# Rescheduling of the set-up work (splits of B and C, modulation tables) across the first units of pass one

A Trainium2 kernel in raw Bass, reviewed for correctness before it was run.

## The reference

~~~python
import numpy as np
import jax
import jax.numpy as jnp
def _softmax(x, axis=-1):
    return jax.nn.softmax(x, axis=axis)
def _gelu(x):
    return jax.nn.gelu(x, approximate=True)
def _silu(x):
    return jax.nn.silu(x)
def _sigmoid(x):
    return jax.nn.sigmoid(x)
def _layernorm(x, axis=-1, eps=1e-05):
    m = jnp.mean(x, axis=axis, keepdims=True)
    v = jnp.var(x, axis=axis, keepdims=True)
    return (x - m) / jnp.sqrt(v + eps)
def _scatter_add(tgt, idx, src, axis=0):
    return tgt.at[idx].add(src)
def _segment_sum(src, seg, n):
    return jax.ops.segment_sum(src, seg, n)
kernel_name = 'mk_adaln_d1_jaxref_r4_bd4b18'
def setup_inputs(seed: int=0):
    np.random.seed(seed)
    _w = jnp.asarray
    def _L0_attn_setup():
        import jax, jax.numpy as jnp
        import numpy as np
        LN_EPS = 1e-05
        key = jax.random.key(seed)
        ks = jax.random.split(key, 4)
        B_, S, D = (32, 256, 256)
        return {'x': jax.random.normal(ks[0], (B_, S, D), dtype=jnp.float32), 'A': jax.random.normal(ks[1], (D, D), dtype=jnp.float32) * 0.01, 'B': jax.random.normal(ks[2], (D, D), dtype=jnp.float32) * 0.01, 'C': jax.random.normal(ks[3], (D, D), dtype=jnp.float32) * 0.01, 'gamma': jnp.ones((D,), dtype=jnp.float32), 'beta': jnp.zeros((D,), dtype=jnp.float32)}
    _L0_attn_in = _L0_attn_setup()
    def _L0_ffn_setup():
        import jax, jax.numpy as jnp
        import numpy as np
        from jax import lax
        T, B, I, M, O = (64, 64, 256, 256, 256)
        def _xavier(key, shape):
            fan_out, fan_in = shape
            limit = float(np.sqrt(6.0 / (fan_in + fan_out)))
            return jax.random.uniform(key, shape, jnp.float32, -limit, limit)
        key = jax.random.key(seed)
        ks = jax.random.split(key, 9)
        x = jax.random.normal(ks[0], (T, B, I), jnp.float32)
        return {'x': x, 'wf': _xavier(ks[1], (M, I)), 'uf': _xavier(ks[2], (M, M)), 'bf': jnp.zeros((M,), jnp.float32), 'wi': _xavier(ks[3], (M, I)), 'ui': _xavier(ks[4], (M, M)), 'bi': jnp.zeros((M,), jnp.float32), 'wc': _xavier(ks[5], (M, I)), 'uc': _xavier(ks[6], (M, M)), 'bc': jnp.zeros((M,), jnp.float32), 'wo': _xavier(ks[7], (O, I)), 'uo': _xavier(ks[8], (O, M)), 'bo': jnp.zeros((O,), jnp.float32), 'in_c': jnp.zeros((M,), jnp.float32)}
    _L0_ffn_in = _L0_ffn_setup()
    _L0_c = _w((lambda *s: np.random.randn(*s).astype(np.float32) * 0.05)(8, 256))
    _L0_wmod = _w((lambda *s: np.random.randn(*s).astype(np.float32) * 0.05)(256, 6 * 256) * 256 ** (-0.5))
    _d = {'L0_attn_x': _L0_attn_in['x'], 'L0_attn_A': _L0_attn_in['A'], 'L0_attn_B': _L0_attn_in['B'], 'L0_attn_C': _L0_attn_in['C'], 'L0_attn_gamma': _L0_attn_in['gamma'], 'L0_attn_beta': _L0_attn_in['beta'], 'L0_ffn_wf': _L0_ffn_in['wf'], 'L0_ffn_uf': _L0_ffn_in['uf'], 'L0_ffn_bf': _L0_ffn_in['bf'], 'L0_ffn_wi': _L0_ffn_in['wi'], 'L0_ffn_ui': _L0_ffn_in['ui'], 'L0_ffn_bi': _L0_ffn_in['bi'], 'L0_ffn_wc': _L0_ffn_in['wc'], 'L0_ffn_uc': _L0_ffn_in['uc'], 'L0_ffn_bc': _L0_ffn_in['bc'], 'L0_ffn_wo': _L0_ffn_in['wo'], 'L0_ffn_uo': _L0_ffn_in['uo'], 'L0_ffn_bo': _L0_ffn_in['bo'], 'L0_ffn_in_c': _L0_ffn_in['in_c'], 'L0_c': _L0_c, 'L0_wmod': _L0_wmod}
    _x0 = _d['L0_attn_x']
    _d['L0_attn_x'] = jax.random.normal(jax.random.fold_in(jax.random.key(seed), 1), (8, 1024, 256), dtype=_x0.dtype)
    del _x0
    return _d
def reference(L0_attn_x, L0_attn_A, L0_attn_B, L0_attn_C, L0_attn_gamma, L0_attn_beta, L0_ffn_wf, L0_ffn_uf, L0_ffn_bf, L0_ffn_wi, L0_ffn_ui, L0_ffn_bi, L0_ffn_wc, L0_ffn_uc, L0_ffn_bc, L0_ffn_wo, L0_ffn_uo, L0_ffn_bo, L0_ffn_in_c, L0_c, L0_wmod):
    def _L0_attn_ref(x, A, B, C, gamma, beta):
        import jax, jax.numpy as jnp
        import numpy as np
        LN_EPS = 1e-05
        batch, seq_len, d = x.shape
        xb = jnp.einsum('bsd,ed->sbe', x, B)
        def step(h, xb_t):
            h = jnp.tanh(h @ A.T + xb_t)
            y = h @ C.T
            return (h, y)
        h0 = jnp.zeros((batch, d), dtype=x.dtype)
        _, ys = jax.lax.scan(step, h0, xb)
        out = jnp.transpose(ys, (1, 0, 2)) + x
        mu = jnp.mean(out, axis=-1, keepdims=True)
        var = jnp.mean(jnp.square(out - mu), axis=-1, keepdims=True)
        return (out - mu) * jax.lax.rsqrt(var + LN_EPS) * gamma + beta
    def _L0_ffn_ref(x, wf, uf, bf, wi, ui, bi, wc, uc, bc, wo, uo, bo, in_c):
        import jax, jax.numpy as jnp
        import numpy as np
        from jax import lax
        T, B, I, M, O = (64, 64, 256, 256, 256)
        def _xavier(key, shape):
            fan_out, fan_in = shape
            limit = float(np.sqrt(6.0 / (fan_in + fan_out)))
            return jax.random.uniform(key, shape, jnp.float32, -limit, limit)
        batch = x.shape[1]
        c0 = jnp.broadcast_to(in_c, (batch, in_c.shape[0]))
        def step(c, xt):
            ft = jax.nn.sigmoid(xt @ wf.T + c @ uf.T + bf)
            it = jax.nn.sigmoid(xt @ wi.T + c @ ui.T + bi)
            gt = jnp.tanh(xt @ wc.T + c @ uc.T + bc)
            c = ft * c + it * gt
            return (c, None)
        c_final, _ = lax.scan(step, c0, x)
        h = jnp.tanh(jnp.einsum('tbi,oi->tbo', x, wo) + c_final @ uo.T + bo)
        return h
    x = L0_attn_x
    mod = (_silu(L0_c) @ L0_wmod).reshape(L0_c.shape[0], 6, 1, -1)
    sa, ca, ga, sb, cb, gb = (mod[:, 0], mod[:, 1], mod[:, 2], mod[:, 3], mod[:, 4], mod[:, 5])
    ga = (2 * (ga >= 0) - 1) * jnp.maximum(jnp.abs(ga), 0.25)
    gb = (2 * (gb >= 0) - 1) * jnp.maximum(jnp.abs(gb), 0.25)
    h = _layernorm(x, axis=-1) * (1 + ca) + sa
    x = x + ga * _L0_attn_ref(h, L0_attn_A, L0_attn_B, L0_attn_C, L0_attn_gamma, L0_attn_beta)
    h = _layernorm(x, axis=-1) * (1 + cb) + sb
    x = x + gb * _L0_ffn_ref(h, L0_ffn_wf, L0_ffn_uf, L0_ffn_bf, L0_ffn_wi, L0_ffn_ui, L0_ffn_bi, L0_ffn_wc, L0_ffn_uc, L0_ffn_bc, L0_ffn_wo, L0_ffn_uo, L0_ffn_bo, L0_ffn_in_c)
    return x
_drawn_inputs = setup_inputs
def setup_inputs(seed=0):
    import zlib
    import numpy as np
    out = dict(_drawn_inputs(seed))
    spreads = {'L0_attn_gamma': (1.0, 0.2),
     'L0_attn_beta': (0.0, 0.36),
     'L0_ffn_bf': (0.0, 0.8),
     'L0_ffn_bi': (0.0, 0.8),
     'L0_ffn_bc': (0.0, 0.657),
     'L0_ffn_bo': (0.0, 0.489),
     'L0_ffn_in_c': (0.0, 0.8)}
    factors = {'L0_attn_A': 8.0,
     'L0_attn_B': 8.0,
     'L0_attn_C': 8.0,
     'L0_ffn_wf': 2.867,
     'L0_ffn_uf': 5.144,
     'L0_ffn_ui': 4.082}
    for name, (base, spread) in spreads.items():
        noise = np.random.default_rng([zlib.crc32(name.encode()), seed]).standard_normal(out[name].shape)
        drawn = base * np.exp(spread * noise) if base else spread * noise
        out[name] = jnp.asarray(drawn.astype(out[name].dtype))
    for name, factor in factors.items():
        out[name] = (out[name] * factor).astype(out[name].dtype)
    return out
~~~

## The kernel before

This version passed the check below.

Parts that the change does not touch are left out, as marked.

~~~python
import concourse.bass as bass
from concourse import mybir
from contextlib import ExitStack
class At:
    def __init__(self, i, c):
        self.i, self.c = i, c
    def lin(self, k, c0=0):
        c = k * self.c + c0
        return c if isinstance(self.i, int) else self.i * (2 * k) + c
    def half(self, k, back, c0=0):
        c = k * ((self.c - back) // 2) + c0
        return c if isinstance(self.i, int) else self.i * k + c
def adaln_kernel(nc, x, A, B, C, gamma, beta, wf, uf, bf, wi, ui, bi, wc, uc, bc, wo, uo, bo, in_c, cond, wmod, out):
    f32 = mybir.dt.float32
    f32r = mybir.dt.float32r
    i32 = mybir.dt.int32
    ALU = mybir.AluOpType
    ACT = mybir.ActivationFunctionType
    AX = mybir.AxisListType
    P = 128
    NB, S, D = x.shape
    K = P // NB
    L = S // K
    H = D // P
    SKIP = 8
    PAIRS = L // 2
    SP0 = SKIP // 2
    RP1 = PAIRS - SP0
    W = 2 * D
    GROUP = 8
    NG = PAIRS // GROUP
    GC = 2 * GROUP * K
    RING = 2 * GROUP
    EPS = 1e-5
    TOL = 2.0 ** -18
# ... lines 36 to 38 left out
    TAIL = G0 + PAIRS
    CS = G0 - 1
    R1LAG = 6
    UNITS1 = PAIRS + 4
    RAW = 8
    LATE = ["wf", "wi", "wc", "uf", "ui", "uc", "wo", "uo"]
    LOADS = {1: ["B", "A", "wmod", "C"], 2: ["affine"], 3: ["wf"], 4: ["wi"], 5: ["wc"], 6: ["bias"]}
# ... lines 46 to 48 left out
    h_park = nc.dram_tensor("h_park", [PAIRS, P, W], f32, kind="Internal").ap()
    ctx = ExitStack()
    with ctx:
        def sb(name, shape, dt=f32):
            return ctx.enter_context(nc.sbuf_tensor(name, shape, dt))
        def sem(name):
            return ctx.enter_context(nc.semaphore(name))
# ... lines 56 to 59 left out
        AT = sb("AT", [P, H, D])
        uoT = sb("uoT", [P, H, D])
        SPLIT = ["C", "wf", "wi", "wc", "uf", "ui", "uc", "wo"]
# ... lines 63 to 67 left out
        sbt = sb("sbt", [P, D])
        gbT = sb("gbT", [P, H, NB])
        bias = sb("bias", [P, 4, H])
        c0 = sb("c0", [P, H])
        c0hi = sb("c0hi", [P, H], f32r)
        c0lo = sb("c0lo", [P, H], f32r)
        state = sb("state", [P, PAIRS * W])
        hi = sb("hi", [P, 2, H, NB, GC], f32r)
        lo = sb("lo", [P, 2, H, NB, GC], f32r)
        xin = sb("xin", [P, 2, W])
        htok = sb("htok", [P, 2, W])
# ... lines 79 to 107 left out
        EARLY = ["B", "A", "C"]
        NAMES = EARLY + LATE
# ... lines 110 to 117 left out
        beta_b = state[:, at + D:at + 2 * D]
        cn = state[0:NB, at + W:at + W + D]
        csig = state[0:NB, at + W + D:at + 2 * W]
        at += 2 * W
        scT = state[:, at:at + H * NB].rearrange("p (k b) -> p k b", k=H)
        scE = state[:, at + D:at + D + H * P].rearrange("p (k b n) -> p k b n", k=H, b=NB)
        at += W
        ga = state[:, at:at + D]
        gmag = state[:, at + D:at + 2 * D]
        gs = state[:, at + 2 * D:at + 2 * D + H * NB].rearrange("p (k b) -> p k b", k=H)
        gm = state[:, at + 3 * D:at + 3 * D + H * NB].rearrange("p (k b) -> p k b", k=H)
        def bank(name):
            return ctx.enter_context(nc.psum_tensor(name, [P, 512], f32))
        psR, psC, psT, psF, psI, psG, psW, psO = (bank(n) for n in (
            "psR", "psC", "psT", "psF", "psI", "psG", "psW", "psO"))
        psB = psW
        BANK = dict(zip(NAMES, (psI, psG, psI, psG, psO, psI, psG, psO, psI, psG, psO)))
# ... lines 135 to 171 left out
        q_mod = sem("q_mod")
        q_tab = sem("q_tab")
        q_tables = sem("q_tables")
        a_x = [sem(f"a_xin{i}") for i in range(2)]
# ... lines 176 to 241 left out
        of_start = [*q_w.values(), *q_wm, q_cond, q_affine, q_bias, q_wT, q_whi, q_wcopy, q_wlo, q_sig, q_silu, q_scTp,
                    q_scT, q_mod, q_tab, q_tables, *a_x, a_stats, a_mv, a_ve, a_rstd, a_tmp, a_h, *a_park, a_T, a_hT,
                    a_hl, a_sc, a_B, a_xb, a_r, a_pre, a_tanh, a_end]
        of_middle = [*s_x, *s_h, s_r, s_pre, s_tanh, s_hsh, s_hsl, s_skip, s_C, s_y, s_stA, s_mvA, s_veA, s_rA, s_tmpA,
# ... lines 246 to 278 left out
        def tposed(m):
            return psT[:, m * 2 * P:(m + 1) * 2 * P].rearrange("p (t b k) -> p t b k", t=2, b=NB)
        def ring(buf, v, ref, back, m):
            g, p = (ref - back) // GROUP, v.lin(1, -back - GROUP * ((ref - back) // GROUP))
# ... lines 283 to 347 left out
                    clear(of_start)
                if ref == TAIL + 4:
                    clear(of_middle)
            left = sp.alloc_register("rounds_sp")
            sp.reg_mov(left, K)
            with sp.Fori(0, left) as r:
                sp.dma_start(cn, cond).then_inc(q_cond, 16)
                sp.dma_start(wm[0], wmod_v[:, :, 0:W]).then_inc(q_wm[0], 16)
                walk(sp, RUNS1, unit1)
                sp.wait_ge(a_park[0], 16 * (PAIRS // 2))
                sp.wait_ge(a_park[1], 16 * (PAIRS // 2))
                sp.wait_ge(a_T, PAIRS)
                walk(sp, RUNS2, unit2)
                sp.wait_ge(s_out, 16 * PAIRS)
                sp.wait_ge(k_flag, 1)
                sp.reg_mov(left, sp.value_load(again[0:1, 0:1], min_val=0, max_val=K))
                sp.wait_ge(r_over, r * 4 + 4)
                apart(sp)
                clear(of_end)
                sp.sem_inc(r_next, 1)
        @block.gpsimd
        def _(pool):
            pool.memset(ident[:, :], 0.0).then_inc(q_ident, 1)
            pool.wait_ge(q_ident, 1)
            pool.affine_select(out=ident[:, :], in_=ident[:, :], compare_op=ALU.not_equal, fill=1.0, base=0,
                               pattern=[[-1, P]], channel_multiplier=1).then_inc(q_ident, 1)
            pool.memset(mhalf[:, :], -0.5).then_inc(q_ident, 1)
            pool.memset(ones[:, :], 1.0).then_inc(q_ident, 1)
            pool.memset(epst[:, :], EPS).then_inc(q_ident, 1)
            pool.memset(h_skip[:, :], 0.0).then_inc(q_ident, 1)
            pool.wait_ge(q_ident, 6)
            def weight(name):
                if name in whi:
                    pool.wait_ge(q_wcopy, nth_split(name) + 1)
                    pool.wait_ge(q_whi, NAMES.index(name) + 1)
                    pool.tensor_tensor(wlo[name][:, :, :], whole(name), whi[name][:, :, :].bitcast(f32),
                                       ALU.subtract).then_inc(q_wlo, 1)
            def unit1(v, ref):
                if ref == 1:
                    weight("B")
                if has(ref, 1, PAIRS):
                    pool.wait_ge(a_mv, v.lin(2))
                    pool.tensor_tensor(ve[:, :], mv[:, :, 1], epst[:, :], ALU.add).then_inc(a_ve, 1)
                    pool.wait_ge(a_ve, v.lin(1))
                    pool.tensor_tensor(rstd[:, :], ve[:, :], mhalf[:, :], ALU.pow).then_inc(a_rstd, 1)
                    if ref == 1:
                        pool.wait_ge(q_tab, 2)
                    for tt in range(2):
                        pool.wait_ge(a_sc, v.lin(2, tt - 1))
                        h = htok[:, (ref - 1) % 2, tt * D:(tt + 1) * D]
                        pool.tensor_tensor(h, h, sa, ALU.add).then_inc(a_h, 1)
                if ref == 2:
                    weight("C")
            def state_low(v, tt):
                pool.wait_ge(s_hsh, v.lin(2, -2 * CS + tt + 1))
                pool.tensor_tensor(hs_lo[:, tt, :, :], hs[:, tt, :, :], hs_hi[:, tt, :, :].bitcast(f32),
                                   ALU.subtract).then_inc(s_hsl, 1)
            def unit2(v, ref):
                if has(ref, 3, PAIRS):
                    pool.wait_ge(s_scB, v.lin(2, -4))
                    h2 = h2tok[:, :].rearrange("p (t d) -> p t d", t=2)
                    pool.tensor_tensor(h2, h2, sbt[:, :].rearrange("p (o d) -> p o d", o=1).broadcast_to([P, 2, D]),
                                       ALU.add).then_inc(s_h2, 1)
                if has(ref, G0 + 1, PAIRS):
                    pool.wait_ge(s_i, v.lin(2, -2 * G0))
                    pool.wait_ge(s_g, v.lin(2, -2 * G0))
                    pool.tensor_tensor(gi[:, :, :], gi[:, :, :], gg[:, :, :], ALU.mult).then_inc(s_ig, 1)
                if has(ref, CS, PAIRS - CS):
                    state_low(v, 0)
                if has(ref, 1, PAIRS):
                    pool.wait_ge(s_x[(ref - 1) % 2], v.half(16, 1, 16))
                    xg = xin[:, (ref - 1) % 2, :].rearrange("p (t d) -> p t d", t=2)
                    pool.tensor_tensor(xg, xg, gab[:, :].rearrange("p (o d) -> p o d", o=1).broadcast_to([P, 2, D]),
                                       ALU.add).then_inc(s_xg, 1)
                if has(ref, 2, PAIRS):
                    pool.wait_ge(s_mvB, v.lin(2, -2))
                    if ref >= 3:
                        pool.wait_ge(s_rA, v.lin(1, -1))
                    pool.tensor_tensor(ve[:, :], mvb[:, :, 1], epst[:, :], ALU.add).then_inc(s_veB, 1)
                    pool.wait_ge(s_veB, v.lin(1, -1))
                    pool.tensor_tensor(rstdb[:, :], ve[:, :], mhalf[:, :], ALU.pow).then_inc(s_rB, 1)
                if has(ref, 1, PAIRS):
                    pool.wait_ge(s_mvA, v.lin(2))
                    if ref >= 2:
                        pool.wait_ge(s_rB, v.lin(1, -1))
                    pool.tensor_tensor(ve[:, :], mv[:, :, 1], epst[:, :], ALU.add).then_inc(s_veA, 1)
                    pool.wait_ge(s_veA, v.lin(1))
                    pool.tensor_tensor(rstd[:, :], ve[:, :], mhalf[:, :], ALU.pow).then_inc(s_rA, 1)
                if has(ref, CS, PAIRS - CS):
                    state_low(v, 1)
                if 1 <= ref <= len(LATE):
                    weight(LATE[ref - 1])
                if has(ref, O0, PAIRS):
                    pool.wait_ge(s_ot, v.lin(1, -O0 + 1))
                    for m in range(H):
                        o4 = ow_of(ref)[:, m * GC:(m + 1) * GC].rearrange("p (t b k) -> p t b k", t=2, b=NB)
                        g4 = gbT[:, m:m + 1, :].rearrange("p o (b k) -> p o b k", k=1).broadcast_to([P, 2, NB, K])
                        pool.tensor_tensor(o4, o4, g4, ALU.mult).then_inc(s_ob, 1)
            def body():
                walk(pool, RUNS1, unit1)
                pool.wait_ge(q_tab, 16)
                walk(pool, RUNS2, unit2)
            rounds(pool, body, "pool")
        @block.scalar
        def _(act):
            act.wait_ge(q_ident, 6)
            act.activation(cnt[:, :], ones[:, :], ACT.Sigmoid).then_inc(q_table, 1)
            act.wait_ge(q_table, 1)
            def weight(name):
                act.wait_ge(q_wT, NAMES.index(name) + 1)
                if name in whi:
                    if name in LATE[2:]:
                        act.wait_ge(q_wlo, LATE.index(name) + 1)
                    act.activation(whole(name), BANK[name][:, :].rearrange("p (k d) -> p k d", k=H), ACT.Copy).then_inc(q_wcopy, 1)
                dst = {"A": AT, "uo": uoT}.get(name)
                dst = whi[name] if dst is None else dst
                act.activation(dst[:, :, :], BANK[name][:, :].rearrange("p (k d) -> p k d", k=H), ACT.Copy).then_inc(q_whi, 1)
            def prepare():
                act.wait_ge(q_cond, 16)
                act.activation(csig, cn, ACT.Sigmoid).then_inc(q_sig, 1)
                weight("B")
                weight("A")
            def tanhs(sem_in, sem_out, v, tt, back, apart):
                if not apart:
                    act.wait_ge(sem_in, v.lin(4, -4 * back + 2 * tt + H))
                    act.activation(hs[:, tt, :, :], pre[:, :].rearrange("p (m n) -> p m n", m=H), ACT.Tanh).then_inc(sem_out, H)
                    return
                for m in range(H):
                    act.wait_ge(sem_in, v.lin(4, -4 * back + 2 * tt + m + 1))
                    act.activation(hs[:, tt, m, :], pre[:, m * P:(m + 1) * P], ACT.Tanh).then_inc(sem_out, 1)
            def unit1(v, ref):
                rec = has(ref, R1LAG, RP1)
                if rec:
                    tanhs(a_pre, a_tanh, v, 0, R1LAG, True)
                if has(ref, 3, PAIRS):
                    act.wait_ge(a_T, v.lin(1, -2))
                    if ref >= 5:
                        act.wait_ge(a_B, v.lin(1, -4))
                    act.activation(hmT_hi[:, (ref - 3) % 2, :], (psT, psC)[(ref - 3) % 2][:, :], ACT.Copy).then_inc(a_hT, 1)
                if rec:
                    tanhs(a_pre, a_tanh, v, 1, R1LAG, True)
                if has(ref, 4, PAIRS):
                    act.wait_ge(a_B, v.lin(1, -3))
                    act.activation(row(pair1(v, ref, 4), 1), psB[:, :], ACT.Copy).then_inc(a_xb, 1)
                if has(ref, 1, PAIRS):
                    act.wait_ge(a_rstd, v.lin(1))
                    for tt in range(2):
                        act.wait_ge(a_tmp, v.lin(2, tt - 1))
                        h = htok[:, (ref - 1) % 2, tt * D:(tt + 1) * D]
                        act.activation(h, h, ACT.Copy, scale=rstd[:, tt:tt + 1]).then_inc(a_sc, 1)
                if ref == 1:
                    weight("C")
            def state_of(v, ref, tt):
                if ref > CS:
                    act.wait_ge(s_hsl, v.lin(2, -2 * CS + tt - 1))
                if ref < G0:
                    for m in range(H):
                        act.wait_ge(s_r, v.lin(4, 2 * tt + m + 1))
                        act.activation(hs[:, tt, m, :], (psR, psF)[m][:, 0:P], ACT.Tanh).then_inc(s_tanh, 1)
                else:
                    tanhs(s_pre, s_tanh, v, tt, G0, False)
                if ref >= CS:
                    act.wait_ge(s_tanh, v.lin(4, 2 * tt + 2))
                    if ref > CS:
                        act.wait_ge(s_C, v.lin(1))
                    act.activation(hs_hi[:, tt, :, :], hs[:, tt, :, :], ACT.Copy).then_inc(s_hsh, 1)
            def unit2(v, ref):
                if 1 <= ref <= len(LATE):
                    weight(LATE[ref - 1])
                if has(ref, 0, PAIRS):
                    state_of(v, ref, 0)
                if has(ref, G0 + 1, PAIRS) and pos(ref - 1) < GROUP - 1:
                    act.wait_ge(s_c, v.lin(1, -G0))
                    act.activation(chi[:, :, :], cst[:, :, :], ACT.Copy).then_inc(s_chi, 1)
                if has(ref, 3, PAIRS):
                    act.wait_ge(s_T, v.lin(1, -2))
                    for m in range(H):
                        act.activation(ring(hi, v, ref, 3, m), tposed(m), ACT.Copy).then_inc(s_hi, 1)
                if has(ref, 0, PAIRS):
                    state_of(v, ref, 1)
                if has(ref, O0, PAIRS) and pos(ref) == 0:
                    act.wait_ge(s_U, (ref - O0) // GROUP + 1)
                    if ref > O0:
                        act.wait_ge(s_ws, 2 * (ref - O0))
                    for m in range(H):
                        act.activation(uvec[:, m, :], psC[:, m * GC:(m + 1) * GC], ACT.Identity,
                                       bias=bias[:, 3, m:m + 1]).then_inc(s_u, 1)
                if has(ref, 2, PAIRS):
                    act.wait_ge(s_rB, v.lin(1, -1))
# ... lines 537 to 553 left out
                prepare()
                walk(act, RUNS1, unit1)
                act.wait_ge(q_bias, 16 * 5)
                walk(act, RUNS2, unit2)
            rounds(act, body, "act")
        @block.vector
        def _(dve):
            dve.wait_ge(q_ident, 6)
            n_tab = [0]
            def halfw(t, tt):
                return t[:, tt * D:(tt + 1) * D]
            def tab(ins):
                n_tab[0] += 1
                ins.then_inc(q_tab, 1)
            def tabs_done():
                dve.wait_ge(q_tab, n_tab[0])
            def prepare():
                dve.wait_ge(q_sig, 1)
                dve.tensor_tensor(csig, cn, csig, ALU.mult).then_inc(q_silu, 1)
                dve.wait_ge(q_scTp, 1)
                dve.tensor_copy(scT, psR[:, 0:H * NB].rearrange("p (k b) -> p k b", k=H)).then_inc(q_scT, 1)
                dve.tensor_copy(scE, psR[:, 0:H * NB].rearrange("p (k b o) -> p k b o", k=H, o=1)
                                .broadcast_to([P, H, NB, K])).then_inc(q_scT, 1)
                dve.wait_ge(a_x[0], 16)
                for tt in range(2):
                    dve.bn_stats(st[:, tt, :], halfw(xin[:, 0, :], tt)).then_inc(a_stats, 1)
                dve.wait_ge(q_mod, 1)
                tab(dve.tensor_scalar(ca1, psC[:, D:W], 1.0, None, ALU.add))
                tab(dve.tensor_copy(sa, psC[:, 0:D]))
                tabs_done()
            def tables():
                dve.wait_ge(q_mod, 4)
                tab(dve.tensor_copy(sbt[:, :], psO[:, D:W]))
                tab(dve.tensor_scalar(cb1[:, :], psF[:, 0:D], 1.0, None, ALU.add))
                gbp = psR[:, D:D + H * NB].rearrange("p (k b) -> p k b", k=H)
                for src, up, down in ((psO[:, 0:D], ga, gmag), (gbp, gs, gm)):
                    tab(dve.tensor_scalar(up, src, 0.25, None, ALU.max))
                    tab(dve.tensor_scalar(down, src, -0.25, None, ALU.min))
                tabs_done()
                for src, up, down in ((psO[:, 0:D], ga, gmag), (gbp, gs, gm)):
                    tab(dve.scalar_tensor_tensor(up, src, 0.0, up, ALU.is_ge, ALU.mult))
                    tab(dve.scalar_tensor_tensor(down, src, 0.0, down, ALU.is_lt, ALU.mult))
                tabs_done()
                tab(dve.tensor_tensor(ga, ga, gmag, ALU.add))
                tab(dve.tensor_tensor(gbT[:, :, :], gs, gm, ALU.add))
                tabs_done()
                dve.wait_ge(q_affine, 16 * 2)
                tab(dve.tensor_tensor(gag[:, :], ga, gamma_b, ALU.mult))
                tab(dve.tensor_tensor(gab[:, :], ga, beta_b, ALU.mult))
                tabs_done()
            def initial():
                dve.wait_ge(q_bias, 16 * 5)
                tab(dve.tensor_copy(c0hi[:, :], c0[:, :]))
                tabs_done()
                dve.tensor_tensor(c0lo[:, :], c0[:, :], c0hi[:, :].bitcast(f32), ALU.subtract).then_inc(q_tables, 1)
            def adds(sem_in, sem_out, v, tt, back, p, apart):
                if not apart:
                    dve.wait_ge(sem_in, v.lin(4, -4 * back + 2 * tt + H))
                    xb = row(p, 1).rearrange("p (m t n) -> p m t n", m=H, t=2)[:, :, tt, :]
                    dve.tensor_tensor(pre[:, :].rearrange("p (m n) -> p m n", m=H),
                                      psR[:, 0:D].rearrange("p (m n) -> p m n", m=H), xb, ALU.add).then_inc(sem_out, H)
                    return
                for m in range(H):
                    dve.wait_ge(sem_in, v.lin(4, -4 * back + 2 * tt + m + 1))
                    xb = row(p, 1, m * 2 * P + tt * P, P)
                    dve.tensor_tensor(pre[:, m * P:(m + 1) * P], (psR, psF)[m][:, 0:P], xb, ALU.add).then_inc(sem_out, 1)
            def unit1(v, ref):
                rec, norm = has(ref, R1LAG, RP1), has(ref, 1, PAIRS)
                src, dst = xin[:, (ref - 1) % 2, :], htok[:, (ref - 1) % 2, :]
                def count(tt):
                    if has(ref, 1, PAIRS - 1):
                        if tt == 0:
                            dve.wait_ge(a_x[ref % 2], v.half(16, 0, 16))
                            dve.wait_ge(a_mv, v.lin(2))
                            apart(dve)
                        dve.bn_stats(st[:, tt, :], halfw(xin[:, ref % 2, :], tt)).then_inc(a_stats, 1)
                if rec:
                    dve.wait_ge(a_xb, v.lin(1, 1 - R1LAG))
                    adds(a_r, a_pre, v, 0, R1LAG, v.lin(1, SP0 - R1LAG), True)
                if norm:
                    dve.wait_ge(a_stats, v.lin(2))
                    if ref >= 2:
                        dve.wait_ge(a_ve, v.lin(1, -1))
                    apart(dve)
                    for tt in range(2):
                        dve.bn_aggr(mv[:, tt, :], st[:, tt, :]).then_inc(a_mv, 1)
                    if ref >= 3:
                        dve.wait_ge(a_T, v.lin(1, -2))
                        dve.wait_ge(a_park[(ref - 1) % 2], v.half(16, 1))
                    for tt in range(2):
                        dve.wait_ge(a_mv, v.lin(2, tt - 1))
                        dve.scalar_tensor_tensor(halfw(dst, tt), halfw(src, tt), mv[:, tt, 0:1], ca1,
                                                 ALU.subtract, ALU.mult).then_inc(a_tmp, 1)
                if rec:
                    adds(a_r, a_pre, v, 1, R1LAG, v.lin(1, SP0 - R1LAG), True)
                if has(ref, 3, PAIRS):
                    dve.wait_ge(a_hT, v.lin(1, -2))
                    dve.tensor_tensor(hmT_lo[:, (ref - 3) % 2, :], (psT, psC)[(ref - 3) % 2][:, :], hmT_hi[:, (ref - 3) % 2, :].bitcast(f32),
                                      ALU.subtract).then_inc(a_hl, 1)
                count(0)
                count(1)
                if ref == 3:
                    tables()
            def unit2(v, ref):
                rec, post, outp = has(ref, 0, PAIRS), has(ref, 1, PAIRS), has(ref, O0, PAIRS)
                bk = (ref - 1) % 2
                if rec:
                    if ref >= G0:
                        adds(s_r, s_pre, v, 0, 0, v.lin(1), False)
                if has(ref, G0 + 1, PAIRS):
                    dve.wait_ge(s_fc, v.lin(1, -G0))
                    dve.wait_ge(s_ig, v.lin(1, -G0))
                    dve.tensor_tensor(cst[:, :, :], gf[:, :, :], gi[:, :, :], ALU.add).then_inc(s_c, 1)
                if post:
                    dve.wait_ge(s_C, v.lin(1))
                    dve.wait_ge(s_h[bk], v.half(16, 1, 16))
                    dve.tensor_tensor(y, psC[:, :], htok[:, bk, :], ALU.add).then_inc(s_y, 1)
                if has(ref, G0 + 1, PAIRS) and pos(ref - 1) < GROUP - 1:
                    dve.wait_ge(s_c, v.lin(1, -G0))
                    dve.wait_ge(s_chi, v.lin(1, -G0 - grp(ref - 1)))
                    dve.tensor_tensor(clo[:, :, :], cst[:, :, :], chi[:, :, :].bitcast(f32), ALU.subtract).then_inc(s_clo, 1)
                if has(ref, 2, PAIRS):
                    dve.wait_ge(s_stB, v.lin(2, -2))
                    if ref >= 3:
                        dve.wait_ge(s_veB, v.lin(1, -2))
                    apart(dve)
                    for tt in range(2):
                        dve.bn_aggr(mvb[:, tt, :], stb[:, tt, :]).then_inc(s_mvB, 1)
                if post:
                    dve.wait_ge(s_y, v.lin(1))
                    apart(dve)
                    for tt in range(2):
                        dve.bn_stats(st[:, tt, :], halfw(y, tt)).then_inc(s_stA, 1)
                if has(ref, 2, PAIRS):
                    if ref >= 3:
                        dve.wait_ge(s_T, v.lin(1, -2))
                    for tt in range(2):
                        dve.wait_ge(s_mvB, v.lin(2, tt - 3))
                        dve.scalar_tensor_tensor(halfw(h2tok, tt), row(v.lin(1, -2), 1, tt * D, D), mvb[:, tt, 0:1],
                                                 cb1[:, :], ALU.subtract, ALU.mult).then_inc(s_tmpB, 1)
                if post:
# ... lines 695 to 725 left out
                if outp:
# ... lines 727 to 734 left out
                    for m in range(H):
                        dve.tensor_tensor(
                            ow_of(ref)[:, m * GC:(m + 1) * GC].rearrange("p (t b k) -> p b t k", t=2, b=NB),
                            psW_of(ref)[:, m * GC:(m + 1) * GC].rearrange("p (b t k) -> p b t k", b=NB, t=2),
                            uvec[:, m:m + 1, bass.ds(p * (2 * K), 2 * K)].rearrange("p o (t k) -> p o t k", t=2)
                            .broadcast_to([P, NB, 2, K]),
                            ALU.add).then_inc(s_ws, 1)
                back = back_of(ref)
# ... lines 743 to 765 left out
                if ref == TAIL - 1:
                    dve.wait_ge(k_sum, 1)
                    dve.tensor_scalar(miss[:, :], psR[0:1, 0:1], P * D - 0.5, float(K), ALU.is_lt, ALU.mult).then_inc(k_diff, 1)
                    dve.wait_ge(k_diff, 5)
                    dve.tensor_copy(again[:, :], miss[:, :]).then_inc(k_flag, 1)
            def body():
# ... lines 772 to 777 left out
                dve.wait_ge(a_end, 2)
                to = hs[:, 1, :, :].rearrange("p m (b k) -> p (m b) k", b=NB)
                dve.tensor_copy(to[:, :, 1:K], h_end[:, :].rearrange("p (m k) -> p m k", k=K)[:, :, 0:K - 1]).then_inc(a_end, 1)
                dve.memset(to[:, :, 0:1], 0.0).then_inc(a_end, 1)
# ... lines 782 to 785 left out
        def _(pe):
            pe.wait_ge(q_ident, 6)
            def table(j, ps):
# ... lines 789 to 792 left out
                last.then_inc(q_mod, 1)
            def weight(name):
                pe.wait_ge(q_w[name], 16)
                n, last, split = place(name)
                if last is None and BANK[name] is psO:
                    pe.wait_ge(q_tab, 14)
                if last is not None:
                    pe.wait_ge(q_whi, last + 1)
# ... lines 801 to 807 left out
            def prepare():
                pe.wait_ge(q_silu, 1)
                for k in range(H):
                    last = pe.transpose(psR[:, k * NB:(k + 1) * NB], csig[:, k * P:(k + 1) * P], ident[0:NB, 0:NB])
                last.then_inc(q_scTp, 1)
                pe.wait_ge(q_scT, 2)
                table(0, psC)
                weight("B")
                weight("A")
            def tables():
                table(1, psO)
                table(2, psF)
                for m in range(H):
                    for k in range(H):
                        last = pe.matmul(psR[:, D + m * NB:D + (m + 1) * NB], wm[2][:, k, D + m * P:D + (m + 1) * P],
                                         scT[:, k, :], start=(k == 0), stop=(k == H - 1))
                last.then_inc(q_mod, 1)
            def recur(sem_in, sem_free, sem_out, v, tt, back, first, apart, xb=None):
                for k in range(H):
                    if not first:
                        pe.wait_ge(sem_in, v.lin(4, -4 * back + 2 * tt - 1 + k))
                    for m in range(H):
                        if k == 0 and m == 1 and apart and not first:
                            pe.wait_ge(sem_free, v.lin(4, -4 * back + 2 * tt))
                        ps = (psR, psF)[m][:, 0:P] if apart else psR[:, m * P:(m + 1) * P]
                        ins = pe.matmul(ps, AT[:, k, m * P:(m + 1) * P], hs[:, 1 - tt, k, :],
                                        start=(k == 0 and (apart or m == 0)),
                                        stop=(k == H - 1 and (apart or m == H - 1) and xb is None), skip_group_check=True)
                        if k == H - 1 and xb is not None:
                            ins = pe.matmul(ps, ident[:, :], xb(m), start=False, stop=True, skip_group_check=True)
                        if k == H - 1 and apart:
                            ins.then_inc(sem_out, 1)
                if not apart:
                    ins.then_inc(sem_out, H)
            def unit1(v, ref):
                rec = has(ref, R1LAG, RP1)
                if rec:
                    if ref == R1LAG:
                        pe.wait_ge(a_end, 1)
                        pe.wait_ge(q_whi, 2)
                    recur(a_tanh, a_pre, a_r, v, 0, R1LAG, ref == R1LAG, True)
                def times_b(back, first, end):
                    if not has(ref, back, PAIRS):
                        return
                    if first == 0:
                        if ref == back:
                            pe.wait_ge(q_whi, 1)
                            pe.wait_ge(q_wlo, 1)
                        else:
                            pe.wait_ge(a_xb, v.lin(1, -back))
                        pe.wait_ge(a_hT, v.lin(1, 1 - back))
                        pe.wait_ge(a_hl, v.lin(1, 1 - back))
                    for n in range(first, end):
                        m, k = n // (3 * H), n // 3 % H
                        w, h = ((whi, hmT_hi), (whi, hmT_lo), (wlo, hmT_hi))[n % 3]
                        last = pe.matmul(psB[:, m * 2 * P:(m + 1) * 2 * P], w["B"][:, k, m * P:(m + 1) * P],
                                         h[:, (ref - back) % 2, k * 2 * P:(k + 1) * 2 * P],
                                         start=(n % (3 * H) == 0), stop=(n % (3 * H) == 3 * H - 1))
                    if end == 3 * H * H:
                        last.then_inc(a_B, 1)
                times_b(4, 0, 8)
                if rec:
                    recur(a_tanh, a_pre, a_r, v, 1, R1LAG, False, True)
                times_b(4, 8, 3 * H * H)
                if has(ref, 2, PAIRS):
                    if ref >= 4:
                        pe.wait_ge(a_hT, v.lin(1, -3))
                        pe.wait_ge(a_hl, v.lin(1, -3))
                    for tt in range(2):
                        pe.wait_ge(a_h, v.lin(2, tt - 3))
                        for m in range(H):
                            last = pe.transpose((psT, psC)[ref % 2][:, m * 2 * P + tt * P:m * 2 * P + (tt + 1) * P],
                                                htok[:, ref % 2, tt * D + m * P:tt * D + (m + 1) * P], ident[:, :])
                    last.then_inc(a_T, 1)
                if ref == 0:
                    tables()
                if ref == 1:
                    weight("C")
            def split3(ps, name, xhi, xlo, start, stop):
                n = 0
                for m in range(H):
                    for k in range(H):
                        for w, xx in ((whi, xhi), (whi, xlo), (wlo, xhi)):
                            n += 1
                            last = pe.matmul(ps[:, m * GC:(m + 1) * GC], w[name][:, k, m * P:(m + 1) * P], xx(k),
                                             start=(start and n == 1), stop=(stop and n == 6 * H), skip_group_check=True)
                return last
            def unit2(v, ref):
                rec, gates = has(ref, 0, PAIRS), has(ref, G0, PAIRS)
                g, b = grp(ref), v.lin(1, -G0 - GROUP * grp(ref))
                def project(tt, back):
                    if ref - back < CS:
                        pe.wait_ge(s_tanh, v.lin(4, -4 * back + 2 * tt + 2))
                        for k in range(H):
                            last = pe.matmul(psC[:, tt * D:(tt + 1) * D], hs[:, tt, k, :], whole("C")[:, k, :],
                                             start=(k == 0), stop=(k == H - 1))
                        return last
                    pe.wait_ge(s_hsh, v.lin(2, -2 * back - 2 * CS + tt + 1))
                    pe.wait_ge(s_hsl, v.lin(2, -2 * back - 2 * CS + tt + 1))
                    n = 0
                    for k in range(H):
                        for h, c in ((hs_hi, whi), (hs_hi, wlo), (hs_lo, whi)):
                            n += 1
                            last = pe.matmul(psC[:, tt * D:(tt + 1) * D], h[:, tt, k, :], c["C"][:, k, :],
                                             start=(n == 1), stop=(n == 3 * H))
                    return last
                def again_h(tt):
                    if ref < G0:
                        recur(s_tanh, s_tanh, s_r, v, tt, 0, ref == 0 and tt == 0, True,
                              lambda m: row(v.lin(1), 1, m * 2 * P + tt * P, P))
                    else:
                        recur(s_tanh, s_tanh, s_r, v, tt, 0, False, False)
                def gate_x(n):
                    if not gates:
                        return
# ... lines 923 to 985 left out
                if ref == PAIRS + 2:
                    pe.wait_ge(k_diff, 4)
                    pe.matmul(psR[0:1, 0:1], cnt[:, :], ones[:, :], start=True, stop=True).then_inc(k_sum, 1)
                if has(ref, O0, PAIRS) and pos(ref) == 0:
                    pe.wait_ge(s_c, ref - G0)
# ... lines 991 to 1004 left out
                if ref < len(LATE):
                    weight(LATE[ref])
                gate_c(0)
                gate_c(1)
# ... lines 1009 to 1016 left out
_INS = ["L0_attn_x", "L0_attn_A", "L0_attn_B", "L0_attn_C", "L0_attn_gamma", "L0_attn_beta",
        "L0_ffn_wf", "L0_ffn_uf", "L0_ffn_bf", "L0_ffn_wi", "L0_ffn_ui", "L0_ffn_bi", "L0_ffn_wc", "L0_ffn_uc",
        "L0_ffn_bc", "L0_ffn_wo", "L0_ffn_uo", "L0_ffn_bo", "L0_ffn_in_c", "L0_c", "L0_wmod"]
def kernel(**inputs):
# ... lines 1021 to 1026 left out
    for name in _INS:
        a = _np.ascontiguousarray(inputs[name])
        arrays[f"in_{name}_dram"] = a
        args.append(nc.dram_tensor(f"in_{name}_dram", a.shape, _mybir.dt.from_np(a.dtype), kind="ExternalInput").ap())
    shape = inputs["L0_attn_x"].shape
    args.append(nc.dram_tensor("out_0_dram", shape, _mybir.dt.float32, kind="ExternalOutput").ap())
# ... lines 1033 to 1036 left out
~~~

## The change

The set-up of the weights and modulation tables delays the first normalised pairs, so the change moves it off their path. Pool splits B after the first pair is normalised. The transpose, copy and split of C move two units later on the tensor, scalar and Pool engines. The table computation on the vector engine is divided into a part that clears most of the PSUM reads in unit 3 and a remainder in unit 4, and the recurrence waits for the table count before it reuses the PSUM banks.

~~~diff
--- before.py
+++ after.py
@@ -382,10 +382,8 @@
                     pool.wait_ge(q_whi, NAMES.index(name) + 1)
                     pool.tensor_tensor(wlo[name][:, :, :], whole(name), whi[name][:, :, :].bitcast(f32),
                                        ALU.subtract).then_inc(q_wlo, 1)
             def unit1(v, ref):
-                if ref == 1:
-                    weight("B")
                 if has(ref, 1, PAIRS):
                     pool.wait_ge(a_mv, v.lin(2))
                     pool.tensor_tensor(ve[:, :], mv[:, :, 1], epst[:, :], ALU.add).then_inc(a_ve, 1)
                     pool.wait_ge(a_ve, v.lin(1))
@@ -395,10 +393,10 @@
                     for tt in range(2):
                         pool.wait_ge(a_sc, v.lin(2, tt - 1))
                         h = htok[:, (ref - 1) % 2, tt * D:(tt + 1) * D]
                         pool.tensor_tensor(h, h, sa, ALU.add).then_inc(a_h, 1)
-                if ref == 2:
-                    weight("C")
+                if ref in (1, 4):
+                    weight({1: "B", 4: "C"}[ref])
             def state_low(v, tt):
                 pool.wait_ge(s_hsh, v.lin(2, -2 * CS + tt + 1))
                 pool.tensor_tensor(hs_lo[:, tt, :, :], hs[:, tt, :, :], hs_hi[:, tt, :, :].bitcast(f32),
                                    ALU.subtract).then_inc(s_hsl, 1)
@@ -494,9 +492,9 @@
                     for tt in range(2):
                         act.wait_ge(a_tmp, v.lin(2, tt - 1))
                         h = htok[:, (ref - 1) % 2, tt * D:(tt + 1) * D]
                         act.activation(h, h, ACT.Copy, scale=rstd[:, tt:tt + 1]).then_inc(a_sc, 1)
-                if ref == 1:
+                if ref == 3:
                     weight("C")
             def state_of(v, ref, tt):
                 if ref > CS:
                     act.wait_ge(s_hsl, v.lin(2, -2 * CS + tt - 1))
@@ -588,8 +586,10 @@
                 gbp = psR[:, D:D + H * NB].rearrange("p (k b) -> p k b", k=H)
                 for src, up, down in ((psO[:, 0:D], ga, gmag), (gbp, gs, gm)):
                     tab(dve.tensor_scalar(up, src, 0.25, None, ALU.max))
                     tab(dve.tensor_scalar(down, src, -0.25, None, ALU.min))
+            def more_tables():
+                gbp = psR[:, D:D + H * NB].rearrange("p (k b) -> p k b", k=H)
                 tabs_done()
                 for src, up, down in ((psO[:, 0:D], ga, gmag), (gbp, gs, gm)):
                     tab(dve.scalar_tensor_tensor(up, src, 0.0, up, ALU.is_ge, ALU.mult))
                     tab(dve.scalar_tensor_tensor(down, src, 0.0, down, ALU.is_lt, ALU.mult))
@@ -636,8 +636,10 @@
                         dve.wait_ge(a_ve, v.lin(1, -1))
                     apart(dve)
                     for tt in range(2):
                         dve.bn_aggr(mv[:, tt, :], st[:, tt, :]).then_inc(a_mv, 1)
+                    if ref == 3:
+                        tables()
                     if ref >= 3:
                         dve.wait_ge(a_T, v.lin(1, -2))
                         dve.wait_ge(a_park[(ref - 1) % 2], v.half(16, 1))
                     for tt in range(2):
@@ -651,10 +653,10 @@
                     dve.tensor_tensor(hmT_lo[:, (ref - 3) % 2, :], (psT, psC)[(ref - 3) % 2][:, :], hmT_hi[:, (ref - 3) % 2, :].bitcast(f32),
                                       ALU.subtract).then_inc(a_hl, 1)
                 count(0)
                 count(1)
-                if ref == 3:
-                    tables()
+                if ref == 4:
+                    more_tables()
             def unit2(v, ref):
                 rec, post, outp = has(ref, 0, PAIRS), has(ref, 1, PAIRS), has(ref, O0, PAIRS)
                 bk = (ref - 1) % 2
                 if rec:
@@ -842,8 +844,9 @@
             def unit1(v, ref):
                 rec = has(ref, R1LAG, RP1)
                 if rec:
                     if ref == R1LAG:
+                        pe.wait_ge(q_tab, 14)
                         pe.wait_ge(a_end, 1)
                         pe.wait_ge(q_whi, 2)
                     recur(a_tanh, a_pre, a_r, v, 0, R1LAG, ref == R1LAG, True)
                 def times_b(back, first, end):
@@ -880,9 +883,9 @@
                                                 htok[:, ref % 2, tt * D + m * P:tt * D + (m + 1) * P], ident[:, :])
                     last.then_inc(a_T, 1)
                 if ref == 0:
                     tables()
-                if ref == 1:
+                if ref == 3:
                     weight("C")
             def split3(ps, name, xhi, xlo, start, stop):
                 n = 0
                 for m in range(H):
~~~

## The check

The check is the build for the chip, then a run in the instruction-level simulator with its race detector on. The run must end, and the outputs must be finite and agree with the reference within bounds. The ways it can end:

A. it passes
B. a data race: two accesses to the same memory (SBUF, PSUM or DRAM) that nothing orders, a PSUM bank conflict among them
C. a semaphore race: a wait that different increments can meet, or an increment or clear that is not ordered with a wait and can change what the wait sees
D. deadlock or hang: instructions wait on each other for ever, whether the build finds the cycle, the simulator stops, or the run times out
E. NaN or inf turns up in an output or on the way
F. wrong values: finite, but they differ from the reference by more than the check allows
G. a read of memory that was never written or still holds another tile's data, or an access out of bounds
H. the build refuses the kernel: no space, an operand or instruction that the hardware rules do not allow, or a check of the builder such as low-precision accumulation
I. the chip stops the program with an error

## The review, before the run

With the given shapes, PAIRS = 32, SP0 = 4, R1LAG = 6, D = 256 and W = 512. Units 1 to 6 must be emitted singly, because `ref == back` (4) and `ref == R1LAG` (6) already select one-time behaviour. `ref == 4` therefore fires once per round.

**psR and psF, table reads against the recurrence.** This is the riskiest part. `tables()` at vector unit 3 reads psO, psF and psR. `more_tables()` at the end of unit 4 reads psO and psR again. PE overwrites psR and psF in `recur` at unit 6.
- The old order came from data flow. PE unit 5 waits for a_h ≥ 8, which follows vector unit 4's a_tmp, and that followed the tables.
- That chain no longer covers `more_tables`, which comes after a_tmp in unit 4.
- The new `pe.wait_ge(q_tab, 14)` covers it. Counts are 2 in `prepare`, 8 after `tables`, 12 after the four selects (the last PSUM reads) and 14 after the two adds. All increments come from one engine, in order.

**psO.** The next writer is `wi`, which already waits for q_tab 14.

**Same-engine reads in the tables.** `more_tables` opens with `tabs_done()`, so q_tab ≥ 8 protects ga, gmag, gs and gm. The emission order of tabs is unchanged, so Pool's `wait_ge(q_tab, 16)` still means the last table.

**Scratch in `state`.** This place deserves the least trust, because the base of `at` is not shown.
- ga, gmag, gs, gm, gamma_b and beta_b now live until the end of vector unit 4, while the scalar engine writes xb rows from unit 4 on (pair 4, then 5).
- Scalar unit 6 comes after scalar unit 5's a_tmp wait, hence after `more_tables`. Only the rows written in units 4 and 5 could overlap.
- The old code already left the unit-4 row unordered against the tables, so only row 5 is new exposure.
- The affine and ga slices sit at the end of a layout in which the three wmod pieces alone need six rows. With a base near `RAW = 8` they fall around rows 17 to 21, well clear.

**C chain.**
- PE at the end of unit 3 waits for q_whi ≥ 1 before reusing psI, and B's two scalar reads precede that count.
- The scalar engine at the end of unit 3 waits for q_wT ≥ 3. Pool at unit 4 waits for q_wcopy ≥ 2 and q_whi ≥ 3.
- The order B, A, C is kept on every engine, so no count can be met by the wrong weight.
- Raw C is read by PE before its first a_B, and every xb write waits for a_B.
- If whole("C") shared memory with whole("B"), the scalar engine's a_rstd ≥ 3 follows Pool's unit 1 split.

**B chain.** Pool's split now ends unit 1. PE's first use at unit 4 waits for q_wlo ≥ 1 and q_whi ≥ 1.

**Deadlock.**
- Vector unit 3 now needs q_mod ≥ 4 before a_tmp. PE produces it in unit 0, before the unit-2 transpose behind a_T ≥ 1, which vector unit 3 already needed.
- PE unit 3 needs a_h ≥ 4 (Pool unit 2), with no dependence on C.
- Scalar unit 3 then needs q_wT 3 from PE unit 3. Scalar unit 4 gives a_hT 2, which vector unit 4 needs before `more_tables`.
- PE units 4 and 5 need nothing from `more_tables`, and vector unit 4 needs nothing from PE unit 6. The affine load was issued at unit 2. No cycle appears.

**Rounds and clears.** PE's q_tab wait in unit 6 precedes its existing q_tab wait for `wi`. Any clear that was safe after the latter is safe after the former.

**Numerics and legality.** The same instructions run on the same operands, only moved. No shape, dtype or allocation changes, so finiteness and error are unchanged.

The remaining doubt is whether a load in the omitted SP code relied on C's raw buffer being free after PE unit 1.

A 88%, B 6%, C 1%, D 2%, E 0.5%, F 1%, G 0.5%, H 0.5%, I 0.5%

Forecast: A

## The result

The version passed the check.

## An earlier try

An earlier version of this change failed with a data race:

~~~text
PsumBankConflict: PSUM bank conflict (core 0): PE WRITE(psR) and the earlier DVE READ(psR) both use PSUM bank 0, partitions 0-31, and nothing orders them: the earlier instruction is DVE instruction #44 and engine PE is only synchronized with DVE instructions through #38. Two engines may not access one 2048-byte PSUM bank within the same 32-partition quadrant at the same time, reads included and whether or not their bytes overlap (here partitions 0-127 on DVE and 0-127 on PE): the bank is one single-ported RAM per partition and the hardware does not arbitrate. On trn2 the NEFF runs to completion and NRT reports TRAINIUM_NC_ERROR_TYPE_PSUM_COLLISION (NRT_EXEC_COMPLETED_WITH_ERR, code 1004), a colliding read can return corrupted data and a colliding Activation or DVE write is mostly dropped; measured for every pairing of a PE write, an Activation read or write and a DVE read or write in one block, clean across quadrants and across banks. Order the two with a semaphore wait, or put them on different banks. (neuron-cc's scheduler fences such pairs, in a pass concourse does not run; Tile serializes the accesses to each PSUM bank.)
[cut]
~~~

From that version to this one:

~~~diff
--- before.py
+++ after.py
@@ -839,18 +839,19 @@
                             ins = pe.matmul(ps, ident[:, :], xb(m), start=False, stop=True, skip_group_check=True)
                         if k == H - 1 and apart:
                             ins.then_inc(sem_out, 1)
                 if not apart:
                     ins.then_inc(sem_out, H)
             def unit1(v, ref):
                 rec = has(ref, R1LAG, RP1)
                 if rec:
                     if ref == R1LAG:
+                        pe.wait_ge(q_tab, 14)
                         pe.wait_ge(a_end, 1)
                         pe.wait_ge(q_whi, 2)
                     recur(a_tanh, a_pre, a_r, v, 0, R1LAG, ref == R1LAG, True)
                 def times_b(back, first, end):
                     if not has(ref, back, PAIRS):
                         return
                     if first == 0:
                         if ref == back:
                             pe.wait_ge(q_whi, 1)
~~~

## Which parts matter

Each of these was run through the same check:

- the change without its part at lines 386 to 387 (from `if ref == 1:`) of the kernel before: passed the check
- the change without its part at lines 399 to 400 (from `if ref == 2:`) of the kernel before: deadlocked ("DeadlockException: Deadlock detected! / simulate(): machine quiescent with 5 timeline(s) still parked — deadlock: /   core 0 I-1522: parked on SemWait { wait: SyncWait { sync_type: semaphore, id: 135, ant_name: Some("a_rstd"), wait_mode: sem_ge_imm, wait_value: Some(3), wait_reg: None }, receive_overhead_ns: 4 }")
- the change without its part at lines 846 to 884 (from `pe.wait_ge(a_end, 1)`) of the kernel before: failed with a data race ("PsumBankConflict: PSUM bank conflict (core 0): PE WRITE(psR) and the earlier DVE READ(psR) both use PSUM bank 0, partitions 0-31, and nothing orders them: the earlier instruction is DVE instruction #44 and engine PE is only synchronized with DVE instructions through #38. Two engines may not access one 2048-byte PSUM bank within the same 32-partition quadrant at the same time, reads included and whether or not their bytes overlap (here partitions 0-127 on DVE and 0-127 on PE): the bank is one single-ported RAM per partition and the hardware does not arbit")

## Why

**psR between the tables and the recurrence.** This is the place that decided the outcome. The vector engine reads psR in `tables()` (unit 3) and again, through `gbp`, in the selects of `more_tables()` (end of unit 4). PE overwrites psR in `recur`, first at unit 6.

Without the new wait, the latest vector instruction PE knows of at that point is the one behind the waits of PE's own unit 5. There the transposes wait for a_h up to 8 and, more tightly, `pe.wait_ge(a_hl, v.lin(1, -3))` gives 2. Both values rest on vector unit 4: a_hl = 2 is posted by its `hmT_lo` subtract, and a_h = 8 is posted by Pool behind its a_tmp; both of these vector instructions come before `more_tables()`.

The line `pe.wait_ge(q_tab, 14)` closes this. The count is 2 after `prepare`, 8 after `tables()`, 12 after the four selects and 14 after the two adds. One engine posts all of them, so 14 implies that the last psR read is done.

The earlier try lacked only this line. It failed with "PE WRITE(psR) and the earlier DVE READ(psR)", naming DVE instruction #44 with PE synchronized "through #38". If waits are not numbered, the six steps fit the code. After the `hmT_lo` subtract that posts a_hl = 2 come two `bn_stats`, two selects on psO, then two selects on `gbp`. The sixth is the last psR read.

The run without the part at lines 846 to 884 gave the same message. It also moved PE's C back to unit 1, so the earlier try is the cleaner proof.

By the count, a threshold of 8 would cover only `tables()` and leave the selects open, while 12 would already cover the PSUM reads (both not run).

**The C chain.** In code order, the scalar engine waits `act.wait_ge(a_rstd, v.lin(1))` inside unit 3 and copies C at the end of unit 3. Pool posts the third a_rstd in its unit 3 and splits C at the end of unit 4. Pool therefore posts a_rstd 3 before it waits for C.

With Pool's part left out, C stays at the end of Pool's unit 2. Pool then waits there for q_wcopy and q_whi from the end of scalar unit 3. Scalar unit 3 waits for the a_rstd 3 that Pool would post one unit later. The run deadlocked with a wait parked on `a_rstd`, `wait_value: Some(3)`, which matches. That version also has no B split at all, but the parked wait is explained by C alone.

**The B split.** Pool's split now ends unit 1, and PE still waits for `pe.wait_ge(q_wlo, 1)` at unit 4. The run that kept the old `if ref == 1:` as well passed. There B is split twice and q_wlo runs one ahead, so it shows only that an added early split does not fail the check. It does not show that the q_wlo thresholds have slack in general.

**Tables before a_tmp.** Vector unit 3 now waits for q_mod 4 before it posts a_tmp. PE posts all four by the end of unit 0, ahead of its unit-2 transposes, so no cycle forms.

**psO.** `wi` is the next writer of psO and already waits `pe.wait_ge(q_tab, 14)`.

**Not settled.** The position of the table scratch inside `state` and the sharing of raw weight buffers lie in omitted lines; the pass covers them only as a whole. Whether the new order is faster is not shown.

## On a chip

No run on a chip is shown. The Trainium skill's page "PSUM — Partial Sum Buffer" says that a collision on one bank and quadrant is not arbitrated, raises an error and can corrupt data, so psR there rests on the same q_tab wait. The page also says a semaphore increment is a completion signal when it is attached to the producing engine instruction, and `tab` attaches it that way.

## The review in hindsight

The forecast was right. The deciding step was to ask which old dependency ordered psR and to find that "That chain no longer covers `more_tables`, which comes after a_tmp in unit 4", then to count q_tab to 14. The earlier try confirms exactly this.

One link was looser than it could have been. The review named only a_h ≥ 8. The nearest vector instruction that PE has seen is the one behind a_hl ≥ 2, which PE also waits for in unit 5. That too precedes `more_tables()`, so the conclusion stands, and it fits the distance from #38 to #44 in the tool message.

The deadlock paragraph checked that the new order has no cycle, and correctly so. It did not say how narrow the margin is: with Pool's C at unit 2 against the scalar engine's at unit 3, the run hangs. The doubts about `state` and raw C concerned omitted lines and did no harm.

## What to carry to other kernels

When a block of reads is moved later in an engine's stream, find the last increment that the next writer of that PSUM bank actually waits for, and check whether the moved reads now come after it. Order that came free with the data flow can be lost without any change at the writer; where it is, the writer needs an ordering of its own, such as a wait with the threshold counted to the last read. When a producer-consumer chain over several engines is shifted by units, check every stage against the new order: a consumer left early can block the very engine its producer is waiting for.
